# Reordered drain of the token phase: the last two turns on ScalarE, TensorE and VectorE

A Trainium2 kernel in raw Bass, reviewed for correctness before it was run.

## The reference

~~~python
import numpy as np
import jax
import jax.numpy as jnp
def _softmax(x, axis=-1):
    return jax.nn.softmax(x, axis=axis)
def _gelu(x):
    return jax.nn.gelu(x, approximate=True)
def _silu(x):
    return jax.nn.silu(x)
def _sigmoid(x):
    return jax.nn.sigmoid(x)
def _layernorm(x, axis=-1, eps=1e-05):
    m = jnp.mean(x, axis=axis, keepdims=True)
    v = jnp.var(x, axis=axis, keepdims=True)
    return (x - m) / jnp.sqrt(v + eps)
def _scatter_add(tgt, idx, src, axis=0):
    return tgt.at[idx].add(src)
def _segment_sum(src, seg, n):
    return jax.ops.segment_sum(src, seg, n)
kernel_name = 'mk_seq_preln_d1_jaxref_r2_c3e78d'
def setup_inputs(seed: int=0):
    np.random.seed(seed)
    _w = jnp.asarray
    def _L0_attn_setup():
        import jax, jax.numpy as jnp
        import numpy as np
        DIM, H, C = (512, 16, 64)
        D = DIM // H
        GATE_HID = 16
        key = jax.random.key(seed)
        ks = jax.random.split(key, 8)
        B, L = (2, 1024)
        def xav(k, fan_in, fan_out):
            return jax.random.normal(k, (fan_in, fan_out), jnp.float32) * np.sqrt(2.0 / (fan_in + fan_out))
        return {'x': jax.random.normal(ks[0], (B, L, DIM), jnp.float32), 'Wq': xav(ks[1], DIM, DIM), 'bq': jnp.zeros((DIM,), jnp.float32), 'Wk': xav(ks[2], DIM, DIM), 'bk': jnp.zeros((DIM,), jnp.float32), 'Wv': xav(ks[3], DIM, DIM), 'bv': jnp.zeros((DIM,), jnp.float32), 'Wg1': xav(ks[4], DIM, GATE_HID), 'bg1': jnp.zeros((GATE_HID,), jnp.float32), 'Wg2': xav(ks[5], GATE_HID, H * D), 'bg2': jnp.zeros((H * D,), jnp.float32)}
    _L0_attn_in = _L0_attn_setup()
    def _L0_ffn_setup():
        import jax, jax.numpy as jnp
        import numpy as np
        B, S, D = (1, 1024, 512)
        E, K, F = (64, 8, 384)
        SF = 384
        C = 256
        ROUTED_SCALE = 1.0
        def _moe_forward(x, router_w, w_gate, w_up, w_down, ws_gate_up, ws_down):
            T = x.shape[0]
            logits = x.astype(jnp.float32) @ router_w.T
            probs = jax.nn.softmax(logits, axis=-1)
            topk_w, topk_ids = jax.lax.top_k(probs, K)
            topk_w = topk_w / jnp.sum(topk_w, axis=-1, keepdims=True)
            topk_w = topk_w.astype(x.dtype)
            N = T * K
            flat_e = topk_ids.reshape(-1)
            flat_w = topk_w.reshape(-1)
            tok = jnp.arange(N) // K
            onehot = flat_e[:, None] == jnp.arange(E)[None, :]
            pos = jnp.cumsum(onehot, axis=0)[jnp.arange(N), flat_e] - 1
            valid = pos < C
            idx = jnp.where(valid, flat_e * C + pos, E * C)
            x_buf = jnp.zeros((E * C + 1, x.shape[1]), x.dtype).at[idx].set(x[tok])
            xb = x_buf[:E * C].reshape(E, C, -1)
            g = jnp.einsum('ecd,edf->ecf', xb, w_gate)
            u = jnp.einsum('ecd,edf->ecf', xb, w_up)
            h = jax.nn.silu(g) * u
            y = jnp.einsum('ecf,efd->ecd', h, w_down).reshape(E * C, -1)
            safe = jnp.where(valid, idx, 0)
            contrib = y[safe] * (flat_w * valid.astype(flat_w.dtype))[:, None]
            routed = jax.ops.segment_sum(contrib, tok, num_segments=T)
            routed = routed * ROUTED_SCALE
            gu = x @ ws_gate_up
            sg, su = (gu[:, :SF], gu[:, SF:])
            shared = jax.nn.silu(sg) * su @ ws_down
            return routed + shared
        key = jax.random.key(seed)
        ks = jax.random.split(key, 7)
        w = 0.02
        return {'hidden_states': jax.random.normal(ks[0], (B, S, D), jnp.float32), 'router_w': jax.random.normal(ks[1], (E, D), jnp.float32) * w, 'w_gate': jax.random.normal(ks[2], (E, D, F), jnp.float32) * w, 'w_up': jax.random.normal(ks[3], (E, D, F), jnp.float32) * w, 'w_down': jax.random.normal(ks[4], (E, F, D), jnp.float32) * w, 'ws_gate_up': jax.random.normal(ks[5], (D, 2 * SF), jnp.float32) * w, 'ws_down': jax.random.normal(ks[6], (SF, D), jnp.float32) * w}
    _L0_ffn_in = _L0_ffn_setup()
    _d = {'L0_attn_x': _L0_attn_in['x'], 'L0_attn_Wq': _L0_attn_in['Wq'], 'L0_attn_bq': _L0_attn_in['bq'], 'L0_attn_Wk': _L0_attn_in['Wk'], 'L0_attn_bk': _L0_attn_in['bk'], 'L0_attn_Wv': _L0_attn_in['Wv'], 'L0_attn_bv': _L0_attn_in['bv'], 'L0_attn_Wg1': _L0_attn_in['Wg1'], 'L0_attn_bg1': _L0_attn_in['bg1'], 'L0_attn_Wg2': _L0_attn_in['Wg2'], 'L0_attn_bg2': _L0_attn_in['bg2'], 'L0_ffn_router_w': _L0_ffn_in['router_w'], 'L0_ffn_w_gate': _L0_ffn_in['w_gate'], 'L0_ffn_w_up': _L0_ffn_in['w_up'], 'L0_ffn_w_down': _L0_ffn_in['w_down'], 'L0_ffn_ws_gate_up': _L0_ffn_in['ws_gate_up'], 'L0_ffn_ws_down': _L0_ffn_in['ws_down']}
    _x0 = _d['L0_attn_x']
    _d['L0_attn_x'] = jax.random.normal(jax.random.fold_in(jax.random.key(seed), 1), (2, 8192, 512), dtype=_x0.dtype)
    del _x0
    return _d
def reference(L0_attn_x, L0_attn_Wq, L0_attn_bq, L0_attn_Wk, L0_attn_bk, L0_attn_Wv, L0_attn_bv, L0_attn_Wg1, L0_attn_bg1, L0_attn_Wg2, L0_attn_bg2, L0_ffn_router_w, L0_ffn_w_gate, L0_ffn_w_up, L0_ffn_w_down, L0_ffn_ws_gate_up, L0_ffn_ws_down):
    def _L0_attn_ref(x, Wq, bq, Wk, bk, Wv, bv, Wg1, bg1, Wg2, bg2):
        import jax, jax.numpy as jnp
        import numpy as np
        DIM, H, C = (512, 16, 64)
        D = DIM // H
        GATE_HID = 16
        B, L, dim = x.shape
        pad = -L % C
        if pad:
            x = jnp.pad(x, ((0, 0), (0, pad), (0, 0)))
        Lp = L + pad
        def proj(W, b):
            return (x @ W + b).reshape(B, Lp, H, D).transpose(0, 2, 1, 3)
        q, k, v = (proj(Wq, bq), proj(Wk, bk), proj(Wv, bv))
        gate = jax.nn.sigmoid(jax.nn.silu(x @ Wg1 + bg1) @ Wg2 + bg2)
        alpha = 0.9 * gate.reshape(B, Lp, H, D).transpose(0, 2, 1, 3) + 0.1
        Nc = Lp // C
        qc = q.reshape(B, H, Nc, C, D)
        kc = k.reshape(B, H, Nc, C, D)
        vc = v.reshape(B, H, Nc, C, D)
        scores = jnp.einsum('bhncd,bhnkd->bhnck', qc, kc) / np.sqrt(D).astype(np.float32)
        causal = jnp.tril(jnp.ones((C, C), bool))
        scores = jnp.where(causal, scores, -jnp.inf)
        intra = jnp.einsum('bhnck,bhnke->bhnce', jax.nn.softmax(scores, axis=-1), vc)
        intra = intra.reshape(B, H, Lp, D)
        def step(S, inp):
            q_t, k_t, v_t, a_t = inp
            inter_t = jnp.einsum('bhd,bhde->bhe', q_t, S)
            S = a_t[..., None] * S + k_t[..., None] * v_t[..., None, :]
            return (S, inter_t)
        xs = tuple((a.transpose(2, 0, 1, 3) for a in (q, k, v, alpha)))
        S0 = jnp.zeros((B, H, D, D), x.dtype)
        _, inter = jax.lax.scan(step, S0, xs)
        inter = inter.transpose(1, 2, 0, 3)
        out = (inter + intra).transpose(0, 2, 1, 3).reshape(B, Lp, dim)
        return out[:, :L]
    def _L0_ffn_ref(hidden_states, router_w, w_gate, w_up, w_down, ws_gate_up, ws_down):
        import jax, jax.numpy as jnp
        import numpy as np
        B, S, D = (1, 1024, 512)
        E, K, F = (64, 8, 384)
        SF = 384
        C = 256
        ROUTED_SCALE = 1.0
        def _moe_forward(x, router_w, w_gate, w_up, w_down, ws_gate_up, ws_down):
            T = x.shape[0]
            logits = x.astype(jnp.float32) @ router_w.T
            probs = jax.nn.softmax(logits, axis=-1)
            topk_w, topk_ids = jax.lax.top_k(probs, K)
            topk_w = topk_w / jnp.sum(topk_w, axis=-1, keepdims=True)
            topk_w = topk_w.astype(x.dtype)
            N = T * K
            flat_e = topk_ids.reshape(-1)
            flat_w = topk_w.reshape(-1)
            tok = jnp.arange(N) // K
            onehot = flat_e[:, None] == jnp.arange(E)[None, :]
            pos = jnp.cumsum(onehot, axis=0)[jnp.arange(N), flat_e] - 1
            valid = pos < C
            idx = jnp.where(valid, flat_e * C + pos, E * C)
            x_buf = jnp.zeros((E * C + 1, x.shape[1]), x.dtype).at[idx].set(x[tok])
            xb = x_buf[:E * C].reshape(E, C, -1)
            g = jnp.einsum('ecd,edf->ecf', xb, w_gate)
            u = jnp.einsum('ecd,edf->ecf', xb, w_up)
            h = jax.nn.silu(g) * u
            y = jnp.einsum('ecf,efd->ecd', h, w_down).reshape(E * C, -1)
            safe = jnp.where(valid, idx, 0)
            contrib = y[safe] * (flat_w * valid.astype(flat_w.dtype))[:, None]
            routed = jax.ops.segment_sum(contrib, tok, num_segments=T)
            routed = routed * ROUTED_SCALE
            gu = x @ ws_gate_up
            sg, su = (gu[:, :SF], gu[:, SF:])
            shared = jax.nn.silu(sg) * su @ ws_down
            return routed + shared
        b, s, d = hidden_states.shape
        x = hidden_states.reshape(-1, d)
        out = _moe_forward(x, router_w, w_gate, w_up, w_down, ws_gate_up, ws_down)
        return out.reshape(b, s, d)
    x = L0_attn_x
    x = x + _L0_attn_ref(_layernorm(x, axis=-1), L0_attn_Wq, L0_attn_bq, L0_attn_Wk, L0_attn_bk, L0_attn_Wv, L0_attn_bv, L0_attn_Wg1, L0_attn_bg1, L0_attn_Wg2, L0_attn_bg2)
    x = x + _L0_ffn_ref(_layernorm(x, axis=-1), L0_ffn_router_w, L0_ffn_w_gate, L0_ffn_w_up, L0_ffn_w_down, L0_ffn_ws_gate_up, L0_ffn_ws_down)
    return x
_drawn_inputs = setup_inputs
def setup_inputs(seed=0):
    import zlib
    import numpy as np
    out = dict(_drawn_inputs(seed))
    spreads = {'L0_attn_bq': (0.0, 0.1),
     'L0_attn_bk': (0.0, 0.1),
     'L0_attn_bv': (0.0, 0.1),
     'L0_attn_bg1': (0.0, 0.8),
     'L0_attn_bg2': (0.0, 0.1)}
    factors = {'L0_ffn_router_w': 8.0,
     'L0_ffn_w_gate': 8.0,
     'L0_ffn_w_up': 8.0,
     'L0_ffn_w_down': 8.0,
     'L0_ffn_ws_gate_up': 8.0,
     'L0_ffn_ws_down': 8.0}
    for name, (base, spread) in spreads.items():
        noise = np.random.default_rng([zlib.crc32(name.encode()), seed]).standard_normal(out[name].shape)
        drawn = base * np.exp(spread * noise) if base else spread * noise
        out[name] = jnp.asarray(drawn.astype(out[name].dtype))
    for name, factor in factors.items():
        out[name] = (out[name] * factor).astype(out[name].dtype)
    return out
~~~

## The kernel before

This version passed the check below.

Parts that the change does not touch are left out, as marked.

~~~python
import math
from contextlib import ExitStack
import concourse.bass as bass
from concourse import mybir
ACT = mybir.ActivationFunctionType
ALU = mybir.AluOpType
AX = mybir.AxisListType
f32, f32r, bf16, i32 = mybir.dt.float32, mybir.dt.float32r, mybir.dt.bfloat16, mybir.dt.int32
P = 128
DIM = 512
KC = DIM // P
H, D = 16, 32
C = 64
HC = C // 2
GH = 16
COPIES = (0, 32, 64)
GP = 128
BATCH, LEN = 2, 8192
NTOK = BATCH * LEN
TB = 256
NT = TB // P
NS = TB // HC
PAD = HC + 1
NCH = TB // C
NBLK = NTOK // TB
E, TOPK, CAP = 64, 8, 256
F = 384
FC = F // P
SLOTS = E * CAP
ST = CAP // P
ROW = DIM + E
EPS = 1e-5
SCALE = 1.0 / math.sqrt(D)
NEG = -3.0e38
NOWHERE = 32768
GB = 4
WPART = KC * F
WCOLS = 3 * WPART
AHEAD = 4
EARLY = (slice(0, AHEAD + 1), slice(AHEAD + 1, E))
PIECES = ([slice(i * WPART // 2, (i + 1) * WPART // 2) for i in range(4)]
          + [slice(2 * WPART + i * DIM, 2 * WPART + (i + 1) * DIM) for i in range(FC)])
JOBS = {
# ... lines 44 to 46 left out
ORDER = list(JOBS)
# ... lines 48 to 73 left out
def layer_kernel(nc, x, Wq, bq, Wk, bk, Wv, bv, Wg1, bg1, Wg2, bg2, router_w, w_gate, w_up, w_down,
# ... lines 75 to 78 left out
    norm_dram = nc.dram_tensor("norm_rows", (NTOK, ROW), f32, kind="Internal").ap()
    norm_rows = norm_dram.rearrange("(n t p) d -> n p t d", t=NT, p=P)
    counts_dram = nc.dram_tensor("token_counts", (E * NBLK, TB), bf16, kind="Internal").ap()
    ends_dram = nc.dram_tensor("block_ends", (E, NBLK), f32, kind="Internal").ap()
    with nc.allow_non_contiguous_dma(reason="small weights and per-row pieces"):
        phase_tokens(nc, x_rows, Wq, bq, Wk, bk, Wv, bv, Wg1, bg1, Wg2, bg2, router_w,
                     ws_gate_up, ws_down, out_rows, norm_rows, counts_dram, ends_dram)
# ... lines 86 to 88 left out
def phase_tokens(nc, x_rows, Wq, bq, Wk, bk, Wv, bv, Wg1, bg1, Wg2, bg2, router_w, ws_gate_up,
                 ws_down, out_rows, norm_rows, counts_dram, ends_dram):
    ctx = ExitStack()
    with ctx:
        def sb(name, shape, dt=f32):
            return ctx.enter_context(nc.sbuf_tensor(name, shape, dt))
        def sem(name):
            return ctx.enter_context(nc.semaphore(name))
# ... lines 97 to 118 left out
        X = [sb(f"X{i}", [P, NT, DIM]) for i in range(2)]
# ... lines 120 to 124 left out
        XN = sb("XN", [P, NT, DIM])
        XT = [sb(f"XT{i}", [P, KC, TB], f32r) for i in "hl"]
        XB = [sb(f"XB{i}", [P, KC, TB], f32r) for i in "hl"]
# ... lines 128 to 131 left out
        AL = sb("AL", [P, KC, NS * PAD])
        PV = sb("PV", [P, KC * NS, HC // 2])
        RI = sb("RI", [P, KC, TB])
        r_mid = sb("r_mid", [P, KC * NCH])
        QT = [sb(f"QT{i}", [P, KC, TB]) for i in range(2)]
        KT = [sb(f"KT{i}", [P, KC, TB]) for i in range(2)]
        QD = sb("QD", [P, KC, TB])
        KD = RI
        FS = [sb(f"FS{i}", [P, KC, NCH, 2]) for i in range(2)]
        FX = [sb(f"FX{i}", [P, KC, NCH - 1]) for i in range(2)]
        V = sb("V", [P, NT, DIM])
        KTok = sb("KTok", [P, NT, DIM])
        S = sb("S", [P, KC, D])
        U = sb("U", [P, KC, D])
        R = sb("R", [P, NCH, KC, D])
        MX = [sb(f"MX{i}", [P, 8]) for i in range(2)]
        PR = [sb(f"PR{i}", [P, 8, C]) for i in range(2)]
        SU = [sb(f"SU{i}", [P, 8]) for i in range(2)]
        RU = [sb(f"RU{i}", [P, 8]) for i in range(2)]
        AM = [sb(f"AM{i}", [P, 4, P]) for i in range(2)]
        WT = [sb(f"WT{i}", [P, 4, P]) for i in range(2)]
# ... lines 153 to 158 left out
        XR = sb("XR", [P, NT, ROW])
        LT = sb("LT", [2 * E, TB])
        LG = sb("LG", [P, NT, E])
        rmx = sb("rmx", [P, NT])
        PB = sb("PB", [P, NT, E])
# ... lines 164 to 166 left out
        RP = sb("RP", [P, NT, E])
        M = sb("M", [P, NT, E], bf16)
        PW = sb("PW", [P, NT, E])
        CT = [sb(f"CT{i}", [E, TB], bf16) for i in range(2)]
        ends = sb("ends", [E, NBLK + 1])
        TG = sb("TG", [P, TB])
        WG = sb("WG", [P, TB])
        HT = [sb(f"HT{i}", [P, FC, TB], f32r) for i in "hl"]
        bank = [ctx.enter_context(nc.psum_tensor(f"bank{i}", [P, 512], f32)) for i in range(GB)]
        sa = ctx.enter_context(nc.psum_tensor("sa", [P, 2, 512], f32))
        pt_bank = ctx.enter_context(nc.psum_tensor("pt_bank", [P, 512], f32))
        ot_bank = ctx.enter_context(nc.psum_tensor("ot_bank", [P, 512], f32))
# ... lines 179 to 266 left out
        READ = {"DK": (dk_used, 0), "G1": (g1_tanh, 1),
# ... lines 268 to 273 left out
        XT_BANK = (sa[:, 0, :], pt_bank[:, :])
        S_COLS, A_COLS = slice(0, 4 * C), slice(4 * C, 8 * C)
        COUNTS = ot_bank[0:E, 2 * P:2 * P + TB]
# ... lines 277 to 293 left out
        WEIGHT_DMAS = 5 + 3 * len(COPIES)
# ... lines 295 to 448 left out
        def _(act):
# ... lines 450 to 490 left out
            def ktok_evac(t, k):
                act.wait_ge(ktok_filled.sem, t.value(ktok_filled, k))
                act.wait_ge(dk_filled.sem, t.value(dk_filled, back=1))
                nc.scalar.activation(KTok[:, k, :], bank_of(f"KTok{k}")[:, :], ACT.Copy,
                                     scale=math.sqrt(D)).then_inc(ktok_ready.sem, 1)
            def exp(t, u):
                b = u % 2
                act.wait_ge(max_ready.sem, t.value(max_ready, u))
# ... lines 499 to 551 left out
            def step(t):
# ... lines 553 to 556 left out
                ot(t, 0)
                exp(t, 2)
                ot(t, 1)
                exp(t, 3)
                ot(t, 2)
                k_evac(n, 0)
# ... lines 563 to 570 left out
                ktok_evac(n, 1)
                router_exp(t)
                hidden_high(t, 0)
                normalise(m)
                gu(t, 1)
                xt_evac(m, 0)
                hidden_high(t, 1)
                xt_evac(m, 1)
                gu(t, 2)
                exp(n, 0)
                gate1(m)
                hidden_high(t, 2)
                q_evac(m, 0)
                s1_high(m)
                exp(n, 1)
                gate2(m, 0)
            normalise(Turn(0, 0))
            xt_evac(Turn(0, 0), 0)
            xt_evac(Turn(0, 0), 1)
            gate1(Turn(0, 0))
            q_evac(Turn(0, 0), 0)
            s1_high(Turn(0, 0))
            gate2(Turn(0, 0), 0)
            gate2(Turn(0, 0), 1)
            alpha(Turn(0, 0))
            k_evac(Turn(0, 0), 0)
            k_evac(Turn(0, 0), 1)
            q_evac(Turn(0, 0), 1)
            ktok_evac(Turn(0, 0), 0)
            ktok_evac(Turn(0, 0), 1)
            normalise(Turn(0, 1))
            xt_evac(Turn(0, 1), 0)
            xt_evac(Turn(0, 1), 1)
            exp(Turn(0, 0), 0)
            gate1(Turn(0, 1))
            q_evac(Turn(0, 1), 0)
            s1_high(Turn(0, 1))
            exp(Turn(0, 0), 1)
            gate2(Turn(0, 1), 0)
            with act.Fori(0, 31) as pair:
                for odd in range(2):
                    step(Turn(pair, odd))
            gate2(Turn(0, 63), 1)
            alpha(Turn(0, 63))
            ot(Turn(0, 62), 0)
            exp(Turn(0, 62), 2)
            ot(Turn(0, 62), 1)
            exp(Turn(0, 62), 3)
            ot(Turn(0, 62), 2)
            k_evac(Turn(0, 63), 0)
            k_evac(Turn(0, 63), 1)
            ot(Turn(0, 62), 3)
            q_evac(Turn(0, 63), 1)
            x2t(Turn(0, 62), 0)
            x2t(Turn(0, 62), 1)
            lt(Turn(0, 62))
            gu(Turn(0, 62), 0)
            ktok_evac(Turn(0, 63), 0)
            ktok_evac(Turn(0, 63), 1)
            router_exp(Turn(0, 62))
            hidden_high(Turn(0, 62), 0)
            gu(Turn(0, 62), 1)
            hidden_high(Turn(0, 62), 1)
            gu(Turn(0, 62), 2)
            exp(Turn(0, 63), 0)
            hidden_high(Turn(0, 62), 2)
            exp(Turn(0, 63), 1)
            ot(Turn(0, 63), 0)
            exp(Turn(0, 63), 2)
            ot(Turn(0, 63), 1)
            exp(Turn(0, 63), 3)
            ot(Turn(0, 63), 2)
            ot(Turn(0, 63), 3)
            x2t(Turn(0, 63), 0)
            x2t(Turn(0, 63), 1)
            lt(Turn(0, 63))
            gu(Turn(0, 63), 0)
            router_exp(Turn(0, 63))
            hidden_high(Turn(0, 63), 0)
            gu(Turn(0, 63), 1)
            hidden_high(Turn(0, 63), 1)
            gu(Turn(0, 63), 2)
            hidden_high(Turn(0, 63), 2)
        @block.tensor
        def _(pe):
            seen = []
            def take(job, t):
                for name, at in jobs_back(job):
                    if t.next(at).exists:
                        ev, k = READ[name]
                        pe.wait_ge(ev.sem, t.next(at).value(ev, k))
                        break
                return bank_of(job)
            def split_product(out, stationary, moving, first=True, last=True):
                (sh, sl), (mh, ml) = stationary, moving
                nc.tensor.matmul(out, sh, mh, start=first, stop=False)
                nc.tensor.matmul(out, sh, ml, start=False, stop=False)
                return nc.tensor.matmul(out, sl, mh, start=False, stop=last)
            def both(pair, *at):
                return [p[at] for p in pair]
            ALL = slice(None)
            def xt(t, k):
                b = XT_BANK[k]
                pe.wait_ge(xn_ready.sem, t.value(xn_ready))
                if k == 0:
                    pe.wait_ge(a_masked.sem, t.next(-1).value(a_masked, 0))
                for a in range(2):
                    for tile in range(NT):
                        last = nc.tensor.transpose(b[:, a * TB + tile * P:a * TB + (tile + 1) * P],
                                                   XN[:, tile, (2 * k + a) * P:(2 * k + a + 1) * P], ident[:, :])
                last.then_inc(xt_filled.sem, 1)
            def gate1(t):
                b = take("G1", t)
                pe.wait_ge(xl_ready.sem, t.value(xl_ready))
                for c in range(KC):
                    last = split_product(b[0:GP, 0:TB], both(wg1, ALL, c, ALL), both(XT, ALL, c, ALL), c == 0, c == KC - 1)
                last.then_inc(g1_filled.sem, 1)
            def gate2(t, k):
                b = take("G2a" if k == 0 else "G2b", t)
                pe.wait_ge(s1_ready.sem, t.value(s1_ready))
                for a in range(2):
                    m = 2 * k + a
                    last = nc.tensor.matmul(b[:, a * TB:(a + 1) * TB], wg2[:, m * P:(m + 1) * P], sg[:, :], start=True, stop=True)
                last.then_inc(g2_filled.sem, 1)
            def project(t, k, w, filled, names, parts=(0, 1)):
                b = take(names[k], t) if 0 in parts else bank_of(names[k])
                for a in parts:
                    m = 2 * k + a
                    for c in range(KC):
                        last = split_product(b[:, a * TB:(a + 1) * TB], both(w, ALL, c, slice(m * P, (m + 1) * P)),
                                             both(XT, ALL, c, ALL), c == 0, c == KC - 1)
                if 1 in parts:
                    last.then_inc(filled.sem, 1)
            def values(t, tile, chunks=range(KC)):
                b = take(f"V{tile}", t) if 0 in chunks else bank_of(f"V{tile}")
                for c in chunks:
                    last = split_product(b[:, :], both(XT, ALL, c, slice(tile * P, (tile + 1) * P)), both(wv, ALL, c, ALL),
                                         c == 0, c == KC - 1)
# ... lines 709 to 716 left out
            def state_updates(t, odd):
# ... lines 718 to 733 left out
                last.then_inc(dk_filled.sem, 1)
            def scores(t, u):
                tile, half = divmod(u, 2)
                q, k, qd, kd = QT[t.buf], KT[t.buf], QD, KD
# ... lines 738 to 771 left out
                inter((2, 3)).then_inc(scored.sem, 1)
            def turn_probs(t, u):
                pe.wait_ge(p_ready.sem, t.value(p_ready, u))
                pe.wait_ge(w_ready.sem, t.value(w_ready, u - 1) if u else t.value(w_ready, back=1))
# ... lines 776 to 780 left out
                last.then_inc(pt_filled.sem, 1)
            def outputs(t, u):
                tile, half = divmod(u, 2)
                pe.wait_ge(w_ready.sem, t.value(w_ready, u))
# ... lines 785 to 812 left out
                intra(1).then_inc(ot_filled.sem, 1)
            def turn_out(t, tile):
                b = take(f"ATr{tile}", t)
                pe.wait_ge(ot_evac.sem, t.value(ot_evac, 2 * tile + 1))
# ... lines 817 to 857 left out
            def gate_up(t, m):
# ... lines 859 to 864 left out
                last.then_inc(gu_filled.sem, 1)
            def down(t, tile, parts=range(FC)):
                b = take(f"DN{tile}", t) if 0 in parts else bank_of(f"DN{tile}")
                for m in parts:
# ... lines 869 to 881 left out
            def step(t):
                n = t.next()
                m = t.next(2)
                scores(t, 3)
                project(n, 0, wk, k_filled, ("Ka", "Kb"), parts=(0,))
                outputs(t, 1)
                project(n, 0, wk, k_filled, ("Ka", "Kb"), parts=(1,))
                turn_probs(t, 2)
                turn_out(t, 0)
                project(n, 1, wk, k_filled, ("Ka", "Kb"), parts=(0,))
                project(n, 1, wq, q_filled, ("Qa", "Qb"), parts=(0,))
                outputs(t, 2)
                turn_probs(t, 3)
                project(n, 1, wk, k_filled, ("Ka", "Kb"), parts=(1,))
                outputs(t, 3)
                values(n, 0, chunks=(0,))
                turn_out(t, 1)
                project(n, 1, wq, q_filled, ("Qa", "Qb"), parts=(1,))
                values(n, 1, chunks=(0, 1))
# ... lines 901 to 909 left out
                turn_logits(t)
                scores(n, 0)
                ktok(n, 0)
                ktok(n, 1)
# ... lines 914 to 919 left out
                gate_up(t, 2)
                scores(n, 1)
                gate1(m)
                project(m, 0, wq, q_filled, ("Qa", "Qb"))
                down(t, 0, (0, 1))
                turn_probs(n, 0)
                scores(n, 2)
                gate2(m, 0)
                gate2(m, 1)
                down(t, 0, (2,))
                outputs(n, 0)
                down(t, 1, (0, 1))
                down(t, 1, (2,))
                turn_probs(n, 1)
            xt(Turn(0, 0), 0)
            xt(Turn(0, 0), 1)
# ... lines 936 to 939 left out
            project(Turn(0, 0), 0, wk, k_filled, ("Ka", "Kb"))
            project(Turn(0, 0), 1, wk, k_filled, ("Ka", "Kb"), parts=(0,))
            project(Turn(0, 0), 1, wq, q_filled, ("Qa", "Qb"), parts=(0,))
            project(Turn(0, 0), 1, wk, k_filled, ("Ka", "Kb"), parts=(1,))
            values(Turn(0, 0), 0, chunks=(0,))
            project(Turn(0, 0), 1, wq, q_filled, ("Qa", "Qb"), parts=(1,))
            values(Turn(0, 0), 1, chunks=(0, 1))
            values(Turn(0, 0), 0, chunks=(1, 2))
            values(Turn(0, 0), 1, chunks=(2,))
            values(Turn(0, 0), 0, chunks=(3,))
            values(Turn(0, 0), 1, chunks=(3,))
            scores(Turn(0, 0), 0)
            ktok(Turn(0, 0), 0)
            ktok(Turn(0, 0), 1)
            state_updates(Turn(0, 0), 0)
            xt(Turn(0, 1), 0)
            xt(Turn(0, 1), 1)
            state_updates(Turn(0, 0), 1)
            scores(Turn(0, 0), 1)
            gate1(Turn(0, 1))
            project(Turn(0, 1), 0, wq, q_filled, ("Qa", "Qb"))
            turn_probs(Turn(0, 0), 0)
            scores(Turn(0, 0), 2)
            gate2(Turn(0, 1), 0)
            gate2(Turn(0, 1), 1)
            outputs(Turn(0, 0), 0)
            turn_probs(Turn(0, 0), 1)
            with nc.Fori(0, 24, 8, engines=[pe.engine], hint_back_edge=True) as pair:
                for odd in range(16):
                    step(Turn(pair, odd))
            for odd in range(48, 62):
                step(Turn(0, odd))
            scores(Turn(0, 62), 3)
            project(Turn(0, 63), 0, wk, k_filled, ("Ka", "Kb"), parts=(0,))
            outputs(Turn(0, 62), 1)
            project(Turn(0, 63), 0, wk, k_filled, ("Ka", "Kb"), parts=(1,))
            turn_probs(Turn(0, 62), 2)
            turn_out(Turn(0, 62), 0)
            project(Turn(0, 63), 1, wk, k_filled, ("Ka", "Kb"), parts=(0,))
            project(Turn(0, 63), 1, wq, q_filled, ("Qa", "Qb"), parts=(0,))
            outputs(Turn(0, 62), 2)
            turn_probs(Turn(0, 62), 3)
            project(Turn(0, 63), 1, wk, k_filled, ("Ka", "Kb"), parts=(1,))
            outputs(Turn(0, 62), 3)
            values(Turn(0, 63), 0, chunks=(0,))
            turn_out(Turn(0, 62), 1)
            project(Turn(0, 63), 1, wq, q_filled, ("Qa", "Qb"), parts=(1,))
            values(Turn(0, 63), 1, chunks=(0, 1))
            values(Turn(0, 63), 0, chunks=(1, 2))
            x2t(Turn(0, 62), 0)
            x2t(Turn(0, 62), 1)
            values(Turn(0, 63), 1, chunks=(2,))
            values(Turn(0, 63), 0, chunks=(3,))
            values(Turn(0, 63), 1, chunks=(3,))
            router_high(Turn(0, 62))
            router_low(Turn(0, 62))
            gate_up(Turn(0, 62), 0)
            turn_logits(Turn(0, 62))
            scores(Turn(0, 63), 0)
            ktok(Turn(0, 63), 0)
            ktok(Turn(0, 63), 1)
            gate_up(Turn(0, 62), 1)
            state_updates(Turn(0, 63), 0)
            state_updates(Turn(0, 63), 1)
            positions(Turn(0, 62))
            gate_up(Turn(0, 62), 2)
            scores(Turn(0, 63), 1)
            down(Turn(0, 62), 0, (0, 1))
            turn_probs(Turn(0, 63), 0)
            scores(Turn(0, 63), 2)
            down(Turn(0, 62), 0, (2,))
            outputs(Turn(0, 63), 0)
            down(Turn(0, 62), 1, (0, 1))
            down(Turn(0, 62), 1, (2,))
            turn_probs(Turn(0, 63), 1)
            scores(Turn(0, 63), 3)
            outputs(Turn(0, 63), 1)
            turn_probs(Turn(0, 63), 2)
            turn_out(Turn(0, 63), 0)
            outputs(Turn(0, 63), 2)
            turn_probs(Turn(0, 63), 3)
            outputs(Turn(0, 63), 3)
            turn_out(Turn(0, 63), 1)
            x2t(Turn(0, 63), 0)
            x2t(Turn(0, 63), 1)
            router_high(Turn(0, 63))
            router_low(Turn(0, 63))
            gate_up(Turn(0, 63), 0)
            turn_logits(Turn(0, 63))
            gate_up(Turn(0, 63), 1)
            positions(Turn(0, 63))
            gate_up(Turn(0, 63), 2)
            down(Turn(0, 63), 0, (0, 1))
            down(Turn(0, 63), 0, (2,))
            down(Turn(0, 63), 1, (0, 1))
            down(Turn(0, 63), 1, (2,))
        @block.vector
        def _(dve):
            LINKS = 34
            links = [0, None]
            def link(ins):
                ins.then_inc(dve_chain, 1)
                links[0] += 1
                t = links[1]
                dve.wait_ge(dve_chain, links[0] if t is None else t.pair * (2 * LINKS) + (START + t.odd * LINKS + links[0]))
            v = nc.vector
            def bc(ap, n):
                return ap.unsqueeze(2).to_broadcast([ap.shape[0], ap.shape[1], n])
            def mid(ap, n):
                return ap.unsqueeze(1).to_broadcast([ap.shape[0], n, ap.shape[1]])
            def segs(ap):
                return ap.rearrange("p c (s t) -> p (c s) t", t=HC)
            def norm1(t):
                dve.wait_ge(x_loaded.sem, t.value(x_loaded))
                for k in range(NT):
                    ins = v.bn_stats(st1[:, k, :], X[t.buf][:, k, :])
                link(ins)
                apart(dve, dve_apart)
                for k in range(NT):
                    ins = v.bn_aggr(mv1[:, k, :], st1[:, k, :])
                link(ins)
                v.tensor_scalar(ve1[:, :], mv1[:, :, 1], EPS, None, ALU.add).then_inc(var1_ready.sem, 1)
            def shift1(t):
                dve.wait_ge(rstd1_ready.sem, t.value(rstd1_ready))
                dve.wait_ge(xn_ready.sem, t.value(xn_ready, back=1))
                v.scalar_tensor_tensor(sh1[:, :], mv1[:, :, 0], -1.0, rs1[:, :], ALU.mult, ALU.mult).then_inc(shift1_ready.sem, 1)
            running = AL[:, :, :].rearrange("p c (s t) -> p (c s) t", t=PAD)
            def silu1(t):
                dve.wait_ge(g1_tanh.sem, t.value(g1_tanh))
                dve.wait_ge(s1h_ready.sem, t.value(s1h_ready, back=1))
                dve.wait_ge(qd_ready.sem, t.value(qd_ready, back=1))
                link(v.memset(running[:, :, 0:1], 0.0))
                v.scalar_tensor_tensor(s1[:, :], t1[:, :], 1.0, z1[:, :], ALU.add, ALU.mult).then_inc(s1_made.sem, 1)
            def s1_low(t):
                dve.wait_ge(s1h_ready.sem, t.value(s1h_ready))
                v.tensor_tensor(sg[32:64, :], s1[32:64, :], sg[32:64, :].bitcast(f32), ALU.subtract).then_inc(s1_ready.sem, 1)
            def decays(t):
                dve.wait_ge(al_ready.sem, t.value(al_ready))
                for m in range(KC):
                    ins = v.tensor_tensor_scan(AL[:, m, :], AL[:, m, :], seg_start[:, :], 0.0, ALU.mult, ALU.add)
                link(ins)
            def products(t):
                v.tensor_copy(FS[t.buf][:, :, :, :].rearrange("p c n a -> p (c n a)"), running[:, :, HC]).then_inc(fs_ready.sem, 1)
                dve.wait_ge(qd_ready.sem, t.value(qd_ready, back=1))
                v.tensor_tensor(PV[:, :, :], running[:, :, 1:HC // 2 + 1], running[:, :, HC:HC // 2:-1], ALU.mult)
                dve.wait_ge(fs_ready.sem, t.value(fs_ready))
                link(v.tensor_tensor(FX[t.buf][:, :, :], FS[t.buf][:, :, 0:NCH - 1, 1], FS[t.buf][:, :, 1:NCH, 0], ALU.mult))
# ... lines 1087 to 1099 left out
            def state(t, chunks):
                dve.wait_ge(dk_filled.sem, t.value(dk_filled))
                dve.wait_ge(ot_filled.sem, t.value(ot_filled, back=1))
                for c in chunks:
# ... lines 1104 to 1113 left out
                    else:
                        link(ins)
                        v.tensor_tensor(R[:, c + 1, :, :], U[:, :, :], bc(FX[t.buf][:, :, c], D),
                                        ALU.mult).then_inc(r_ready.sem, 1)
            def scores_part(t, u):
                b = u % 2
                dve.wait_ge(scored.sem, t.value(scored, u))
# ... lines 1121 to 1127 left out
                v.tensor_reduce(MX[b][:, :], PR[b][:, :, :], AX.X, ALU.max, negate=True).then_inc(max_ready.sem, 1)
            def decay_part(t, u):
                b = u % 2
                dve.wait_ge(scored.sem, t.value(scored, u))
                later = decay_mask[:, 0:C].unsqueeze(1).unsqueeze(1).to_broadcast([P, 2, 4, C])
                v.tensor_tensor(AM[b][:, :, :].rearrange("p n (x k) -> p x n k", x=2),
                                sa[:, :, A_COLS].rearrange("p x (n k) -> p x n k", k=C), later,
                                ALU.mult).then_inc(a_masked.sem, 1)
            def softmax_b(t, u):
                b = u % 2
                dve.wait_ge(exped.sem, t.value(exped, u))
                link(v.reciprocal(RU[b][:, :], SU[b][:, :]))
                v.tensor_tensor(PR[b][:, :, :], PR[b][:, :, :], bc(RU[b][:, :], C), ALU.mult).then_inc(p_ready.sem, 1)
            def weights(t, u):
                dve.wait_ge(pt_filled.sem, t.value(pt_filled, u))
                dve.wait_ge(a_masked.sem, t.value(a_masked, u))
# ... lines 1144 to 1147 left out
                v.tensor_tensor(WT[u % 2][:, :, :], pt_bank[:, :].rearrange("p (n k) -> p n k", k=P), AM[u % 2][:, :, :],
                                ALU.add).then_inc(w_ready.sem, 1)
            def residual(t, k):
                dve.wait_ge(at_filled.sem, t.value(at_filled, k))
                if k == 0:
                    dve.wait_ge(out_stored.sem, t.value(out_stored, back=1))
                v.tensor_tensor(X2[:, k, :], bank_of(f"ATr{k}")[:, :], X[t.buf][:, k, :], ALU.add).then_inc(x2_ready.sem, 1)
            def variance2(t, k):
                dve.wait_ge(x2_ready.sem, t.value(x2_ready, k))
                link(v.bn_stats(st2[:, k, :], X2[:, k, :]))
# ... lines 1158 to 1211 left out
            def hidden(t, m):
# ... lines 1213 to 1216 left out
                v.scalar_tensor_tensor(WG[:, :], WG[:, :], 0.5, b[:, TB:2 * TB], ALU.mult, ALU.mult).then_inc(gu_ready.sem, 1)
            def hidden_low(t, m):
                dve.wait_ge(hh_ready.sem, t.value(hh_ready, m))
                dve.wait_ge(gu_ready.sem, t.value(gu_ready, m))
# ... lines 1221 to 1243 left out
            def step(t):
                n = t.next()
                m = t.next(2)
                softmax_b(t, 2)
                products(n)
                decay_part(t, 3)
                weights(t, 2)
                residual(t, 0)
                softmax_b(t, 3)
                inverse(n, 0)
                weights(t, 3)
                inverse(n, 1)
                variance2(t, 0)
                residual(t, 1)
                variance2(t, 1)
                norm2(t, 0)
                norm2(t, 1)
# ... lines 1261 to 1267 left out
                shift1(m)
                scores_part(n, 0)
                decay_part(n, 0)
                route_b(t)
                hidden_low(t, 0)
                hidden(t, 1)
                xt_low(m, 0)
                state(n, (0, 1))
                xt_low(m, 1)
                route_rows(t)
                scores_part(n, 1)
                hidden_low(t, 1)
                hidden(t, 2)
                state(n, (2,))
                silu1(m)
                softmax_b(n, 0)
                decay_part(n, 1)
                state(n, (3,))
                hidden_low(t, 2)
                s1_low(m)
                route_c(t)
                weights(n, 0)
                scores_part(n, 2)
                decay_part(n, 2)
                total(t, 0)
                softmax_b(n, 1)
                decays(m)
                weights(n, 1)
                total(t, 1)
                scores_part(n, 3)
            norm1(Turn(0, 0))
            shift1(Turn(0, 0))
# ... lines 1300 to 1304 left out
            products(Turn(0, 0))
            inverse(Turn(0, 0), 0)
            inverse(Turn(0, 0), 1)
            values(Turn(0, 0), 0)
            values(Turn(0, 0), 1)
            norm1(Turn(0, 1))
            shift1(Turn(0, 1))
            scores_part(Turn(0, 0), 0)
            decay_part(Turn(0, 0), 0)
            xt_low(Turn(0, 1), 0)
            state(Turn(0, 0), (0, 1))
            xt_low(Turn(0, 1), 1)
            scores_part(Turn(0, 0), 1)
            state(Turn(0, 0), (2,))
            silu1(Turn(0, 1))
            softmax_b(Turn(0, 0), 0)
            decay_part(Turn(0, 0), 1)
            state(Turn(0, 0), (3,))
            s1_low(Turn(0, 1))
            weights(Turn(0, 0), 0)
            scores_part(Turn(0, 0), 2)
            decay_part(Turn(0, 0), 2)
            softmax_b(Turn(0, 0), 1)
            decays(Turn(0, 1))
            weights(Turn(0, 0), 1)
            scores_part(Turn(0, 0), 3)
            START = links[0]
            with nc.Fori(0, 31, engines=[dve.engine], hint_back_edge=True) as pair:
                for odd in range(2):
                    links[0], links[1] = 0, Turn(pair, odd)
                    step(Turn(pair, odd))
                    assert links[0] == LINKS, links[0]
            links[0], links[1] = START + 62 * LINKS, None
            softmax_b(Turn(0, 62), 2)
            products(Turn(0, 63))
            decay_part(Turn(0, 62), 3)
            weights(Turn(0, 62), 2)
            residual(Turn(0, 62), 0)
            softmax_b(Turn(0, 62), 3)
            inverse(Turn(0, 63), 0)
            weights(Turn(0, 62), 3)
            inverse(Turn(0, 63), 1)
            variance2(Turn(0, 62), 0)
            residual(Turn(0, 62), 1)
            variance2(Turn(0, 62), 1)
            norm2(Turn(0, 62), 0)
            norm2(Turn(0, 62), 1)
            x2t_low(Turn(0, 62), 0)
            x2t_low(Turn(0, 62), 1)
            values(Turn(0, 63), 0)
            values(Turn(0, 63), 1)
            route_a(Turn(0, 62))
            hidden(Turn(0, 62), 0)
            scores_part(Turn(0, 63), 0)
            decay_part(Turn(0, 63), 0)
            route_b(Turn(0, 62))
            hidden_low(Turn(0, 62), 0)
            hidden(Turn(0, 62), 1)
            state(Turn(0, 63), (0, 1))
            route_rows(Turn(0, 62))
            scores_part(Turn(0, 63), 1)
            hidden_low(Turn(0, 62), 1)
            hidden(Turn(0, 62), 2)
            state(Turn(0, 63), (2,))
            softmax_b(Turn(0, 63), 0)
            decay_part(Turn(0, 63), 1)
            state(Turn(0, 63), (3,))
            hidden_low(Turn(0, 62), 2)
            route_c(Turn(0, 62))
            weights(Turn(0, 63), 0)
            scores_part(Turn(0, 63), 2)
            decay_part(Turn(0, 63), 2)
            total(Turn(0, 62), 0)
            softmax_b(Turn(0, 63), 1)
            weights(Turn(0, 63), 1)
            total(Turn(0, 62), 1)
            scores_part(Turn(0, 63), 3)
            softmax_b(Turn(0, 63), 2)
            decay_part(Turn(0, 63), 3)
            weights(Turn(0, 63), 2)
            residual(Turn(0, 63), 0)
            softmax_b(Turn(0, 63), 3)
            weights(Turn(0, 63), 3)
            variance2(Turn(0, 63), 0)
            residual(Turn(0, 63), 1)
            variance2(Turn(0, 63), 1)
            norm2(Turn(0, 63), 0)
            norm2(Turn(0, 63), 1)
            x2t_low(Turn(0, 63), 0)
            x2t_low(Turn(0, 63), 1)
            route_a(Turn(0, 63))
            hidden(Turn(0, 63), 0)
            route_b(Turn(0, 63))
            hidden_low(Turn(0, 63), 0)
            hidden(Turn(0, 63), 1)
            route_rows(Turn(0, 63))
            hidden_low(Turn(0, 63), 1)
            hidden(Turn(0, 63), 2)
            hidden_low(Turn(0, 63), 2)
            route_c(Turn(0, 63))
            total(Turn(0, 63), 0)
            total(Turn(0, 63), 1)
def phase_experts(nc, w_gate, w_up, w_down, out_flat, norm_dram, counts_dram, ends_dram):
    ctx = ExitStack()
    with ctx:
        def sb(name, shape, dt=f32):
            return ctx.enter_context(nc.sbuf_tensor(name, shape, dt))
        def sem(name):
            return ctx.enter_context(nc.semaphore(name))
        ident = sb("ident2", [P, P])
        tokens = sb("tokens", [P, E + AHEAD, ST], i32)
        ENDS = sb("ENDS", [P, E, NBLK])
        PAST = sb("PAST", [P, E, NBLK], bf16)
        slot_no = sb("slot_no", [P, ST])
        first_row = sb("first_row", [P, E + AHEAD])
        blocks = sb("blocks", [P, E + AHEAD, ST])
        count_rows = sb("count_rows", [P, E + AHEAD, ST], i32)
        first_token = sb("first_token", [P, E + AHEAD, ST])
        count_at = [sb(f"count_at{i}", [P, ST], i32) for i in range(2)]
        CR = [sb(f"CR{i}", [P, ST, TB], bf16) for i in range(2)]
        BELOW = sb("BELOW", [P, ST, TB], bf16)
        in_block = sb("in_block", [P, ST])
        WS = [sb(f"WS{i}", [P, WCOLS]) for i in range(2)]
        WH = [sb(f"WH{i}", [P, WCOLS], f32r) for i in range(2)]
        WL = [sb(f"WL{i}", [P, WCOLS], f32r) for i in range(2)]
        XG = [sb(f"XG{i}", [P, ST, ROW + 1]) for i in range(2)]
        XH = [sb(f"XH{i}", [P, KC, CAP], f32r) for i in range(2)]
        XL = [sb(f"XL{i}", [P, KC, CAP], f32r) for i in range(2)]
        row_at = [sb(f"row_at{i}", [P, ST], i32) for i in range(2)]
        sum_at = [sb(f"sum_at{i}", [P, ST], i32) for i in range(2)]
        WC = [sb(f"WC{i}", [P, ST]) for i in range(2)]
        OG = [sb(f"OG{i}", [P, ST, DIM]) for i in range(2)]
        TG = sb("TGe", [P, CAP])
        WG = sb("WGe", [P, CAP])
        HF = sb("HF", [P, FC, CAP])
        HH = sb("HH", [P, FC, CAP], f32r)
        HL = sb("HL", [P, FC, CAP], f32r)
        bank = [ctx.enter_context(nc.psum_tensor(f"ebank{i}", [P, 512], f32)) for i in range(7)]
        TURN, HID, DOWN = (0, 1), (2, 3, 4), (5, 6)
        primed = []
        def event(name, n=1, ahead=1):
            primed.append(Event(sem(name), n, ahead * n))
            return primed[-1]
        ident_made = sem("ident_made")
        ends_in = [sem(f"ends_in{i}") for i in range(2)]
        slots_numbered = sem("slots_numbered")
        rows_known = sem("rows_known")
        list_chain = sem("list_chain")
        pool_apart, dve_apart = sem("pool_apart2"), sem("dve_apart2")
        cleared = sem("cleared")
        begun = sem("begun2")
# ... lines 1456 to 1678 left out
        def _(dve):
# ... lines 1680 to 1725 left out
            def xl(t):
                for k in range(ST):
                    dve.wait_ge(xh_ready.sem, t.value(xh_ready, k))
                    part = slice(k * P, (k + 1) * P)
                    v.tensor_tensor(XL[t.buf][:, :, part], bank[TURN[k]][:, :].rearrange("p (c s) -> p c s", c=KC),
                                    XH[t.buf][:, :, part].bitcast(f32), ALU.subtract).then_inc(xl_ready.sem, 1)
            def hidden_low(t, m):
                dve.wait_ge(hh_ready.sem, t.value(hh_ready, m))
                if m == 0:
# ... lines 1735 to 1745 left out
            with dve.Fori(0, E // 2) as pair:
                for odd in range(2):
                    t = Turn(pair, odd)
                    for m in range(FC):
# ... lines 1750 to 1757 left out
                        if m < 2:
                            split_low(t.next(), 2 * m)
                        hidden_low(t, m)
                        if m < 2:
                            split_low(t.next(), 2 * m + 1)
# ... lines 1763 to 1767 left out
_INS = ['L0_attn_x', 'L0_attn_Wq', 'L0_attn_bq', 'L0_attn_Wk', 'L0_attn_bk', 'L0_attn_Wv', 'L0_attn_bv',
        'L0_attn_Wg1', 'L0_attn_bg1', 'L0_attn_Wg2', 'L0_attn_bg2', 'L0_ffn_router_w', 'L0_ffn_w_gate',
        'L0_ffn_w_up', 'L0_ffn_w_down', 'L0_ffn_ws_gate_up', 'L0_ffn_ws_down']
def kernel(**inputs):
# ... lines 1772 to 1777 left out
    for name in _INS:
        a = _np.ascontiguousarray(inputs[name])
        arrays[f"in_{name}_dram"] = a
        args.append(nc.dram_tensor(f"in_{name}_dram", a.shape, _mybir.dt.from_np(a.dtype), kind="ExternalInput").ap())
    out = nc.dram_tensor("out_0_dram", (BATCH, LEN, DIM), _mybir.dt.float32, kind="ExternalOutput").ap()
# ... lines 1783 to 1786 left out
~~~

## The change

After the steady loop, turn 63 has no successor to overlap with, so its four softmax/output rounds used to run almost serially behind the end of turn 62. The edit interleaves them more tightly. Scores and exponentials of rounds 2 and 3 start earlier, and turn 62's shared-expert down products and final additions fill the gaps between turn 63's rounds. No arithmetic changes; only the issue order on the three engines does.

~~~diff
--- before.py
+++ after.py
@@ -634,12 +634,12 @@
             gu(Turn(0, 62), 2)
             exp(Turn(0, 63), 0)
             hidden_high(Turn(0, 62), 2)
             exp(Turn(0, 63), 1)
+            exp(Turn(0, 63), 2)
             ot(Turn(0, 63), 0)
-            exp(Turn(0, 63), 2)
+            exp(Turn(0, 63), 3)
             ot(Turn(0, 63), 1)
-            exp(Turn(0, 63), 3)
             ot(Turn(0, 63), 2)
             ot(Turn(0, 63), 3)
             x2t(Turn(0, 63), 0)
             x2t(Turn(0, 63), 1)
@@ -1003,21 +1003,21 @@
             state_updates(Turn(0, 63), 1)
             positions(Turn(0, 62))
             gate_up(Turn(0, 62), 2)
             scores(Turn(0, 63), 1)
-            down(Turn(0, 62), 0, (0, 1))
             turn_probs(Turn(0, 63), 0)
             scores(Turn(0, 63), 2)
+            down(Turn(0, 62), 0, (0, 1))
+            outputs(Turn(0, 63), 0)
+            scores(Turn(0, 63), 3)
+            turn_probs(Turn(0, 63), 1)
             down(Turn(0, 62), 0, (2,))
-            outputs(Turn(0, 63), 0)
+            outputs(Turn(0, 63), 1)
+            turn_out(Turn(0, 63), 0)
             down(Turn(0, 62), 1, (0, 1))
+            turn_probs(Turn(0, 63), 2)
+            outputs(Turn(0, 63), 2)
             down(Turn(0, 62), 1, (2,))
-            turn_probs(Turn(0, 63), 1)
-            scores(Turn(0, 63), 3)
-            outputs(Turn(0, 63), 1)
-            turn_probs(Turn(0, 63), 2)
-            turn_out(Turn(0, 63), 0)
-            outputs(Turn(0, 63), 2)
             turn_probs(Turn(0, 63), 3)
             outputs(Turn(0, 63), 3)
             turn_out(Turn(0, 63), 1)
             x2t(Turn(0, 63), 0)
@@ -1368,25 +1368,25 @@
             state(Turn(0, 63), (2,))
             softmax_b(Turn(0, 63), 0)
             decay_part(Turn(0, 63), 1)
             state(Turn(0, 63), (3,))
-            hidden_low(Turn(0, 62), 2)
             route_c(Turn(0, 62))
             weights(Turn(0, 63), 0)
             scores_part(Turn(0, 63), 2)
             decay_part(Turn(0, 63), 2)
+            hidden_low(Turn(0, 62), 2)
+            softmax_b(Turn(0, 63), 1)
+            scores_part(Turn(0, 63), 3)
+            weights(Turn(0, 63), 1)
+            decay_part(Turn(0, 63), 3)
             total(Turn(0, 62), 0)
-            softmax_b(Turn(0, 63), 1)
-            weights(Turn(0, 63), 1)
+            softmax_b(Turn(0, 63), 2)
+            residual(Turn(0, 63), 0)
+            weights(Turn(0, 63), 2)
+            softmax_b(Turn(0, 63), 3)
+            variance2(Turn(0, 63), 0)
             total(Turn(0, 62), 1)
-            scores_part(Turn(0, 63), 3)
-            softmax_b(Turn(0, 63), 2)
-            decay_part(Turn(0, 63), 3)
-            weights(Turn(0, 63), 2)
-            residual(Turn(0, 63), 0)
-            softmax_b(Turn(0, 63), 3)
             weights(Turn(0, 63), 3)
-            variance2(Turn(0, 63), 0)
             residual(Turn(0, 63), 1)
             variance2(Turn(0, 63), 1)
             norm2(Turn(0, 63), 0)
             norm2(Turn(0, 63), 1)
~~~

## The check

The check is the build for the chip, then a run in the instruction-level simulator with its race detector on. The run must end, and the outputs must be finite and agree with the reference within bounds. The ways it can end:

A. it passes
B. a data race: two accesses to the same memory (SBUF, PSUM or DRAM) that nothing orders, a PSUM bank conflict among them
C. a semaphore race: a wait that different increments can meet, or an increment or clear that is not ordered with a wait and can change what the wait sees
D. deadlock or hang: instructions wait on each other for ever, whether the build finds the cycle, the simulator stops, or the run times out
E. NaN or inf turns up in an output or on the way
F. wrong values: finite, but they differ from the reference by more than the check allows
G. a read of memory that was never written or still holds another tile's data, or an access out of bounds
H. the build refuses the kernel: no space, an operand or instruction that the hardware rules do not allow, or a check of the builder such as low-precision accumulation
I. the chip stops the program with an error

## The review, before the run

Only straight-line drain code moves. Loop bodies, helper functions, shapes and dtypes are unchanged, so what matters is whether each helper's waits still hold in the new order.

**Least trusted: `residual(Turn(0, 63), 0)` against `total(Turn(0, 62), 1)` on VectorE.** The helper contains:

`if k == 0: dve.wait_ge(out_stored.sem, t.value(out_stored, back=1))`

`X2` is indexed `X2[:, k, :]` with no `t.buf`, so it has one copy. The wait keeps turn 63 from overwriting it before turn 62's output has left.

With no index, `value` must mean the last increment of that turn. `turn_probs` uses `t.value(w_ready, back=1)` for u = 0 and needs round 3 of the previous turn. `state` uses `t.value(ot_filled, back=1)` the same way. Only k = 0 waits, so this one wait has to cover both tiles of turn 62.

- Old order: `total(62,0)`, `softmax_b(63,1)`, `weights(63,1)`, `total(62,1)`, …, `residual(63,0)`. Both totals precede the wait.
- New order: `total(62,0)`, `softmax_b(63,2)`, `residual(63,0)`, `weights(63,2)`, `softmax_b(63,3)`, `variance2(63,0)`, `total(62,1)`.

The wait asks for all stores of turns 0 to 62. The store of turn 62 needs tile 1, which `total(62,1)` produces four calls later on the same engine. The Trainium skill, "PSUM — Partial Sum Buffer", says the VectorE queue is strict FIFO, so nothing can overtake the blocked wait. A per-tile store does not help, because the last increment is still required.

The bodies of `total` and of the store are not shown. However, a wait on `out_stored` inside `residual` only makes sense if the store reads `X2`, or follows the totals that do.

TensorE would get past `turn_out(63,0)` and `down(62,1,(0,1))` and stop at `outputs(63,2)`. That needs `weights(63,2)`, which is behind the blocked wait. ScalarE stops at `ot(63,2)`.

**Second suspicion: `PR[1]`.** `scores_part(63,3)` now precedes `weights(63,1)`, whose `pt_filled` wait used to show that `turn_probs(63,1)` had finished reading `PR[1]`. TensorE now issues `scores(63,3)` before `turn_probs(63,1)`, so `scored` no longer implies that read either. Safety rests on a `pt_filled` wait for u − 2 in the hidden lines of `scores_part`. Other helpers carry redundant waits (`hidden_low` waits on both `hh_ready` and `gu_ready`), so one is likely. If it is missing, this is a race that occurs before the block.

**Banks.** `turn_out(63,0)` now runs before `down(62,1)`. If `ATr0` followed `DN1` on one bank, `take` would wait for a read that comes later. With four banks, and `Ka` between the two jobs in the steady order, `DN0` or `G2a` is the likelier predecessor. `total(62,0)` does precede `residual(63,0)`. `JOBS` is hidden, so this is not fully closed.

**Checked and safe:**
- `AM[1]`: `weights(63,1)` still precedes `decay_part(63,3)` on the same engine.
- `sa`: `scores(63,3)` follows `outputs(63,0)`. The VectorE reads for u = 2 come straight after `weights(63,0)` and depend on nothing later.
- ScalarE: `exp(63,2)` before `ot(63,0)` needs only `scores_part(63,2)`. `exp(63,3)` before `ot(63,1)` needs `scores_part(63,3)`, which VectorE issues before `weights(63,1)`. There is no cycle.
- `down(62,0,(2,))` needs `hidden_low(62,2)`, which VectorE reaches before `softmax_b(63,1)`.
- Increment order: `scored`, `max_ready`, `a_masked`, `p_ready` and `w_ready` still rise in order u = 0 to 3, each from one engine.
- The `dve_chain` count: every link waits on its own running number, and `links[0]` restarts from `START + 62 * LINKS`. Reordering is harmless.
- Numerics and uninitialised reads: same operations, same operands.

The `out_stored` wait is shown in full and the edit does not relax it, so a stalled run is the main expectation.

Chances: A 8%, B 12%, C 1%, D 75%, E 0.5%, F 2%, G 1%, H 0.25%, I 0.25%.

Forecast: D

## The result

The version failed with a data race.

~~~text
RaceCondition: Single-core race (core 0)
WRITE(AM1) without proper synchronization with prior op READ(AM1) which is DVE instruction #5985, but this WRITE is only synchronized with DVE instructions through #5983.
Prior Instruction I-27383 : DVE TensorTensor wait:S[ot_filled]>=256 out=[dt.float32@WT1_set:[[512, 128], [1, 512]]] in=[dt.float32@pt_bank_set:[[512, 128], [1, 512]], dt.float32@AM1_set:[[512, 128], [1, 512]]] op=AluOpType.add  update:S[w_ready]++1
Current Instruction I-27385 : DVE TensorTensor wait:S[scored]>=260 out=[dt.float32@AM1_set:[[512, 128], [64, 2], [128, 4], [1, 64]]] in=[dt.float32@sa_set+256:[[1024, 128], [512, 2], [1, 256]], dt.float32@decay_mask_set:[[128, 128], [0, 2], [0, 4], [1, 64]]] op=AluOpType.mult  update:S[a_masked]++1
~~~

## The repair

A later version passed the same check. Against the failing version:

~~~diff
--- before.py
+++ after.py
@@ -631,20 +631,20 @@
             hidden_high(Turn(0, 62), 0)
             gu(Turn(0, 62), 1)
             hidden_high(Turn(0, 62), 1)
             gu(Turn(0, 62), 2)
             exp(Turn(0, 63), 0)
             hidden_high(Turn(0, 62), 2)
             exp(Turn(0, 63), 1)
             exp(Turn(0, 63), 2)
             ot(Turn(0, 63), 0)
+            ot(Turn(0, 63), 1)
             exp(Turn(0, 63), 3)
-            ot(Turn(0, 63), 1)
             ot(Turn(0, 63), 2)
             ot(Turn(0, 63), 3)
             x2t(Turn(0, 63), 0)
             x2t(Turn(0, 63), 1)
             lt(Turn(0, 63))
             gu(Turn(0, 63), 0)
             router_exp(Turn(0, 63))
             hidden_high(Turn(0, 63), 0)
             gu(Turn(0, 63), 1)
@@ -1001,28 +1001,28 @@
             gate_up(Turn(0, 62), 1)
             state_updates(Turn(0, 63), 0)
             state_updates(Turn(0, 63), 1)
             positions(Turn(0, 62))
             gate_up(Turn(0, 62), 2)
             scores(Turn(0, 63), 1)
             turn_probs(Turn(0, 63), 0)
             scores(Turn(0, 63), 2)
             down(Turn(0, 62), 0, (0, 1))
+            down(Turn(0, 62), 0, (2,))
+            down(Turn(0, 62), 1, (0, 1))
+            down(Turn(0, 62), 1, (2,))
             outputs(Turn(0, 63), 0)
             scores(Turn(0, 63), 3)
             turn_probs(Turn(0, 63), 1)
-            down(Turn(0, 62), 0, (2,))
             outputs(Turn(0, 63), 1)
+            turn_probs(Turn(0, 63), 2)
             turn_out(Turn(0, 63), 0)
-            down(Turn(0, 62), 1, (0, 1))
-            turn_probs(Turn(0, 63), 2)
             outputs(Turn(0, 63), 2)
-            down(Turn(0, 62), 1, (2,))
             turn_probs(Turn(0, 63), 3)
             outputs(Turn(0, 63), 3)
             turn_out(Turn(0, 63), 1)
             x2t(Turn(0, 63), 0)
             x2t(Turn(0, 63), 1)
             router_high(Turn(0, 63))
             router_low(Turn(0, 63))
             gate_up(Turn(0, 63), 0)
             turn_logits(Turn(0, 63))
@@ -1356,42 +1356,42 @@
             route_a(Turn(0, 62))
             hidden(Turn(0, 62), 0)
             scores_part(Turn(0, 63), 0)
             decay_part(Turn(0, 63), 0)
             route_b(Turn(0, 62))
             hidden_low(Turn(0, 62), 0)
             hidden(Turn(0, 62), 1)
             state(Turn(0, 63), (0, 1))
             route_rows(Turn(0, 62))
-            scores_part(Turn(0, 63), 1)
             hidden_low(Turn(0, 62), 1)
             hidden(Turn(0, 62), 2)
-            state(Turn(0, 63), (2,))
+            scores_part(Turn(0, 63), 1)
+            decay_part(Turn(0, 63), 1)
             softmax_b(Turn(0, 63), 0)
-            decay_part(Turn(0, 63), 1)
-            state(Turn(0, 63), (3,))
             route_c(Turn(0, 62))
             weights(Turn(0, 63), 0)
+            hidden_low(Turn(0, 62), 2)
             scores_part(Turn(0, 63), 2)
             decay_part(Turn(0, 63), 2)
-            hidden_low(Turn(0, 62), 2)
+            state(Turn(0, 63), (2,))
+            state(Turn(0, 63), (3,))
             softmax_b(Turn(0, 63), 1)
+            total(Turn(0, 62), 0)
+            weights(Turn(0, 63), 1)
+            total(Turn(0, 62), 1)
             scores_part(Turn(0, 63), 3)
-            weights(Turn(0, 63), 1)
+            softmax_b(Turn(0, 63), 2)
             decay_part(Turn(0, 63), 3)
-            total(Turn(0, 62), 0)
-            softmax_b(Turn(0, 63), 2)
+            weights(Turn(0, 63), 2)
             residual(Turn(0, 63), 0)
-            weights(Turn(0, 63), 2)
             softmax_b(Turn(0, 63), 3)
+            weights(Turn(0, 63), 3)
             variance2(Turn(0, 63), 0)
-            total(Turn(0, 62), 1)
-            weights(Turn(0, 63), 3)
             residual(Turn(0, 63), 1)
             variance2(Turn(0, 63), 1)
             norm2(Turn(0, 63), 0)
             norm2(Turn(0, 63), 1)
             x2t_low(Turn(0, 63), 0)
             x2t_low(Turn(0, 63), 1)
             route_a(Turn(0, 63))
             hidden(Turn(0, 63), 0)
             route_b(Turn(0, 63))
~~~

## Which parts matter

Each of these was run through the same check:

- the repair without its part at lines 640 to 641 (from `exp(Turn(0, 63), 3)`) of the failing version: passed the check
- only the part of the repair at lines 1365 to 1388 (from `scores_part(Turn(0, 63), 1)`) of the failing version: deadlocked ("DeadlockException: Deadlock detected! / simulate(): machine quiescent with 29 timeline(s) still parked — deadlock: /   core 0 I-1010: parked on DeviceAcquire { device: Engine { engine: Activation, component: WAIT_STAGE }, role: OTHER, parts: DeviceParts { mask: 65535, mode: 0 } }")
- the repair without its part at lines 1010 to 1010 (from `outputs(Turn(0, 63), 0)`) of the failing version: deadlocked ("DeadlockException: Deadlock detected! / simulate(): machine quiescent with 20 timeline(s) still parked — deadlock: /   core 0 I-1010: parked on SemWait { wait: SyncWait { sync_type: semaphore, id: 158, ant_name: Some("ot_filled"), wait_mode: sem_ge_imm, wait_value: Some(258), wait_reg: None }, receive_overhead_ns: 8 }")
- the repair without its part at lines 1013 to 1019 (from `down(Turn(0, 62), 0, (2,))`) of the failing version: failed with a data race ("PsumBankConflict: PSUM bank conflict (core 0): PE WRITE(bank2) and the earlier DVE READ(bank2) both use PSUM bank 2, partitions 0-31, and nothing orders them: the earlier instruction is DVE instruction #5983 and engine PE is only synchronized with DVE instructions through #5982. Two engines may not access one 2048-byte PSUM bank within the same 32-partition quadrant at the same time, reads included and whether or not their bytes overlap (here partitions 0-127 on DVE and 0-127 on PE): the bank is one single-ported RAM per partition and the hardware does n")
- only the part of the repair at lines 640 to 641 (from `exp(Turn(0, 63), 3)`) of the failing version: failed with a data race, as before
- only the part of the repair at lines 1013 to 1019 (from `down(Turn(0, 62), 0, (2,))`) of the failing version: failed with a data race, as before

## Why

The fault is the order of three VectorE calls in the drain:

`scores_part(Turn(0, 63), 3)`
`weights(Turn(0, 63), 1)`
`decay_part(Turn(0, 63), 3)`

`weights` with u = 1 reads `AM[u % 2]`, which is `AM[1]`. `decay_part` with u = 3 writes `AM[b]`, again `AM[1]`. They are now neighbours, and nothing waits for the first to finish before the second starts.

**The message.** Turns 0 to 62 give 63 × 4 = 252 increments of `ot_filled`, and turns 0 to 63 give 256 of `scored`. The printed waits, 256 and 260, fit these with a starting count of 4 on each. That offset is inferred, because the priming lines are left out. On that reading, I-27383 is the add of `weights(63, 1)`, waiting for `outputs(62, 3)`. I-27385 is `decay_part(63, 3)`.

Its only wait, `dve.wait_ge(scored.sem, t.value(scored, u))`, proves nothing about `weights`. `scores_part(63, 3)` had already passed the same wait. On TensorE, `scores(63, 3)` stands before `outputs(63, 1)`, the first call shown there to wait for `w_ready` of round 1.

The add raises `w_ready`, and no shown line of `decay_part` waits on it. VectorE's knowledge of its own completions therefore stops at #5983, while the read is #5985.

**What ordered the pair before.** In the passing version, `total(62, 1)`, `scores_part(63, 3)` and `softmax_b(63, 2)` stood between the two calls. `softmax_b` contains `link(v.reciprocal(RU[b][:, :], SU[b][:, :]))`. `link` raises `dve_chain` and makes VectorE wait for that count. A completed later VectorE instruction covers the earlier ones in the checker's count ("through #5983"). The loop has the same shape: `softmax_b(t, 2)` opens the step before `decay_part(t, 3)`. The edit moved `softmax_b(63, 2)` and `total(62, 1)` behind `decay_part(63, 3)`, and `scores_part(63, 3)` ahead of `weights(63, 1)`.

The `AM[0]` pair, `weights(63, 0)` and `decay_part(63, 2)`, kept `scores_part(63, 2)` between them and was not reported. This suggests an ordering wait in the left-out lines of `scores_part`. If there is one, `scores_part(63, 3)` also ordered the `AM[1]` pair in the passing version, until the edit moved it.

**The repair.** The VectorE part (lines 1365 to 1388) puts `total(62, 1)`, `scores_part(63, 3)` and `softmax_b(63, 2)` back between the two calls. By the code this cures the fault, since a real completion wait lies between read and write again. Its other moves were not run separately.

That part alone deadlocks. On VectorE, `total(62, 1)` now precedes `scores_part(63, 3)`. On ScalarE, `exp(63, 3)` precedes `ot(63, 1)`. On TensorE, `turn_out(63, 0)` precedes `down(62, 1, (2,))`. If `total(62, 1)` waits for that last product (its body is left out), `turn_out` waits for `ot(63, 1)`, which stands behind `exp(63, 3)`. That waits for `scores_part(63, 3)`, behind the blocked `total`. The TensorE moves at 1010 and 1013 to 1019 break the cycle by issuing all `down` calls of turn 62 early. They support the new VectorE order and put no wait between the two VectorE calls: 1013 to 1019 alone still races, and 1010 was not run alone.

Three partial runs test altered programs. Without line 1010, and with 1013 to 1019 alone, the later `down` pieces are never issued. Without 1013 to 1019, they are issued twice. The deadlock and the bank conflict among these say little about the fault.

The ScalarE part is unrelated: the repair passes without it, and alone it leaves the race.

**Not settled.** The failing version also places `residual(63, 0)` before `total(62, 1)`, and `residual` waits on `out_stored` for turn 62. No run removes the race and keeps that order, so whether a hang lay behind the race is not run.

## On a chip

Nothing shown proves harm on a chip. The Trainium skill's VectorE page measures stale data for a read after a write on the same engine without a semaphore. This case is a write after a read, which that page does not measure, and in a strict FIFO queue the earlier read has a head start. The page also says a next op that is not held starts before the pipeline has emptied, and every operand in the message starts at partition 0, so its hold rule gives no barrier here.

## The review in hindsight

The review had the failing pair in hand and closed it wrongly: "`AM[1]`: `weights(63,1)` still precedes `decay_part(63,3)` on the same engine." It took issue order on VectorE as enough. The shown code says otherwise. `link` exists to make VectorE wait for its own instructions, and several shown helpers, `softmax_b` and `norm1` among them, use it between dependent VectorE operations. Asking which completion wait lies between the two calls gives at least `link(v.reciprocal(...))` of `softmax_b(63,2)` in the old order and none in the new. "The `dve_chain` count … Reordering is harmless" checked only the running number and not which accesses those waits separated.

The `PR[1]` suspicion looked for a race in the right area but on another buffer. The report came only after `scores_part(63,3)` in VectorE order, and it does not name `PR1`.

The forecast of a hang rested on `residual(63,0)` standing before `total(62,1)`. That order is real, and the repair reverses it, but the run stopped earlier, at `decay_part(63,3)`. Whether the hang would have followed was not run. Even if it would have, the `AM[1]` race comes sooner in VectorE order, so D was the wrong letter for the first failure.

## What to carry to other kernels

When calls on one engine are reordered, list for each reused buffer the completion wait that stood between its last reader and its next writer, and between each write and the next read, and check that one still stands there. Here the race detector did not accept issue order on VectorE as ordering between a read and a later write. A self-wait such as `link` can protect buffers it never names, so moving the call that holds it can expose a pair elsewhere. When one engine's order changes, re-check the other engines against it: the VectorE part of this repair deadlocked without the matching TensorE order.
